# A change to a kernel

A Trainium2 kernel in raw Bass. Each change is traced through the code before it is run; then its result is given, and at the end why.

## The inputs

The reference program's inputs, by name, type and shape:

~~~text
x: float32 [8, 256, 512]
ctx_2048: float32 [8, 256, 512]
mask_Bx1x2048_bf1: bool [8, 1, 512]
mask_1x1xSxS2_fc1: float32 [1, 1, 256, 256]
mask_Bx1xSxS2_ff1: float32 [8, 1, 256, 256]
L0_xattn_Wq: float32 [256, 256]
L0_xattn_bq: float32 [256]
L0_xattn_Wk: float32 [256, 256]
L0_xattn_bk: float32 [256]
L0_xattn_Wv: float32 [256, 256]
L0_xattn_bv: float32 [256]
L1_xattn_ln1_s: float32 [512]
L1_xattn_ln1_b: float32 [512]
L1_xattn_w_qkv: float32 [512, 1536]
L1_xattn_b_qkv: float32 [1536]
L1_xattn_w_ao: float32 [512, 512]
L1_xattn_b_ao: float32 [512]
L1_xattn_ln2_s: float32 [512]
L1_xattn_ln2_b: float32 [512]
L1_xattn_w_q: float32 [512, 512]
L1_xattn_b_q: float32 [512]
L1_xattn_w_kv: float32 [512, 1024]
L1_xattn_b_kv: float32 [1024]
L1_xattn_w_co: float32 [512, 512]
L1_xattn_b_co: float32 [512]
L1_xattn_ln3_s: float32 [512]
L1_xattn_ln3_b: float32 [512]
L1_xattn_w1: float32 [512, 2048]
L1_xattn_b1: float32 [2048]
L1_xattn_w2: float32 [2048, 512]
L1_xattn_b2: float32 [512]
~~~

## The kernel

This version passes the check below. Parts that the changes do not touch are left out, as marked.

~~~python
from contextlib import ExitStack
import numpy as np
import concourse.bass as bass
from concourse import mybir
F32 = mybir.dt.float32
F32R = mybir.dt.float32r
U8 = mybir.dt.uint8
ALU = mybir.AluOpType
ACT = mybir.ActivationFunctionType
AX = mybir.AxisListType.X
P = 128
NB = 8
S = 256
D = 512
NH = 16
SB = S // P
DC = D // P
HG = 4
NG = NH // HG
QD = P // HG
# ... lines 21 to 27 left out
NEVER = 3.0e38
DMA = 16
NEG_LO, IS_LOW, ONE_AT, FAR_AT = range(4)
class Count:
    def __init__(self, sem, per, before=0):
        self.sem, self.per, self.before = sem, per, before
    def at(self, batch, k):
        return batch * self.per + (self.before + k)
    def wait(self, eng, batch, k):
        eng.wait_ge(self.sem, self.at(batch, k))
def every_batch(eng, body):
    body(0, True, False)
    with eng.Fori(1, NB - 1) as batch:
        body(batch, False, False)
    body(NB - 1, False, True)
class Links:
    def __init__(self, eng, sem):
        self.eng, self.sem, self.n, self.base = eng, sem, 0, 0
# ... lines 46 to 67 left out
    at = {0: [("q", 2)], 1: [("k", 2)], 2: [("q", 3)], 3: [("k", 3)], 4: [("v", 1)]}
# ... lines 69 to 73 left out
    index = {name: n for n, name in enumerate(x for step in sorted(at) for x in at[step])}
    return at, index
def layer0(nc, d, g):
    STEPS, UNITS = 32, 16
    at_full, index_full = layer0_items(False)
    at_last, index_last = layer0_items(True)
    A_ITEMS = 5
    X, ident, sel, row, moments = g["X"], g["ident"], g["sel"], g["row"], g["moments"]
    ps = g["ps"]
    SC, PT, OB, IB = 0, 4, 6, 7
    with ExitStack() as ctx:
        def sb(name, shape, dt=F32):
            return ctx.enter_context(nc.sbuf_tensor(name, shape, dt))
        def sem(name):
            return g["whole"].enter_context(nc.semaphore("l0_" + name))
# ... lines 89 to 97 left out
        raw = sb("raw", [P, 2, D])
# ... lines 99 to 130 left out
        s_score = Count(sem("score"), STEPS)
        s_max = Count(sem("max"), STEPS)
        s_exp = Count(sem("exp"), STEPS)
        s_turn = Count(sem("turn"), 2 * STEPS)
# ... lines 135 to 137 left out
        s_item = Count(sem("item"), len(index_full), A_ITEMS)
# ... lines 139 to 141 left out
        s_low = Count(sem("low"), NG)
# ... lines 143 to 153 left out
        def number_of(batch, name, n):
            if n >= 2 or (name, n) == ("v", 1):
                return batch, index_full[(name, n)] + 1
            if isinstance(batch, int) and batch == 0:
                return 0, [("q", 0), ("k", 0), ("q", 1), ("k", 1), ("v", 0)].index((name, n)) + 1 - A_ITEMS
            return batch - 1, index_full[(name, n)] + 1
        def item_at(batch, last, name, n):
            index = index_last if last else index_full
            return index[(name, n)] + 1
        wq, wk, wv = w0[:, :, 0:D], w0[:, :, D:2 * D], w0[:, :, 2 * D:2 * D + S]
        with nc.Block() as block:
            @block.sync
            def _(eng):
# ... lines 167 to 177 left out
                def batch_loads(batch, first, last):
# ... lines 179 to 182 left out
                    for G in range(NG):
# ... lines 184 to 186 left out
                        for k in range(HG):
                            head = HG * (G % 2) + k
                            for j, dst in enumerate((mean_a, second)):
                                src = out_n[QD * k + HD0 * j:QD * k + HD0 * (j + 1), G % 2, :]
# ... lines 191 to 194 left out
            def _(eng):
                def scores(batch, m):
# ... lines 197 to 200 left out
                    for a, b in ((q1, k1), (q2, k2)):
                        for i in range(2):
                            r = slice(QD * (2 * p + i), QD * (2 * p + i + 1))
                            mm = eng.matmul(ps[:, SC + 2 * p + i, :], a[r, G, P * j:P * (j + 1)], b[r, G, :],
                                            start=(a is q1), stop=(a is q2))
                    mm.then_inc(s_score.sem, 1)
                def turn(batch, m):
                    for i in range(2):
                        (s_cpv, s_cpa)[i].wait(eng, batch, m)
                        for c in range(DC):
                            mm = eng.transpose(ps[:, PT + i, P * c:P * (c + 1)], prob[:, m % 2, i, P * c:P * (c + 1)],
                                               ident[:])
                        mm.then_inc(s_turn.sem, 1)
                def pv(batch, u, first):
# ... lines 215 to 221 left out
                    for c in range(DC):
                        for k in range(HG):
                            mm = eng.matmul(ps[QD * k:QD * (k + 1), OB, P * j:P * (j + 1)], v[:, c, HG * G + k, :],
                                            probT[:, u % 2, k, c, :], start=(c == 0), stop=(c == DC - 1))
                    mm.then_inc(s_pv.sem, 1)
                def item(batch, name, n, number):
# ... lines 228 to 230 left out
                    if name in "qk":
                        w, src = (wq, x_in) if name == "q" else (wk, c_in)
                        for c in range(SB):
                            mm = eng.matmul(bank, w[:, c, P * n:P * (n + 1)], src[:, c, :], start=(c == 0), stop=(c == SB - 1))
                    elif name == "v":
                        for t in range(DC):
                            for c in range(SB):
                                mm = eng.matmul(bank[:, P * t:P * (t + 1)], c_in[:, c, P * t:P * (t + 1)],
                                                wv[:, c, P * n:P * (n + 1)], start=(c == 0), stop=(c == SB - 1))
                    elif name == "turn":
                        s_rz.wait(eng, batch, n + 1)
                        for j in range(DC):
                            mm = eng.transpose(ps[0:HG, IB, P * j:P * (j + 1)], rz[:, HG * j:HG * (j + 1)], ident[:])
                    else:
                        mm = eng.matmul(bank, sel[:], rzT[:], start=True, stop=True)
# ... lines 246 to 252 left out
                def batch_steps(batch, first, last):
                    at, index = (at_last, index_last) if last else (at_full, index_full)
                    for m in range(STEPS):
# ... lines 256 to 263 left out
                        for name, n in at.get(m, []):
                            if m == STEPS - 1 and name == "spread":
                                pv(batch, UNITS - 1, first)
                            if m == 17 and name == "q":
                                s_load.wait(eng, batch + 1, 3 * DMA)
# ... lines 269 to 271 left out
            def _(eng):
                def maxima(batch, m):
                    s_score.wait(eng, batch, m + 1)
# ... lines 275 to 296 left out
                def tile(batch, name, n, first, links):
                    if name == "q":
                        s_free.wait(eng, *number_of(batch, name, n))
                        if not first:
                            s_score.wait(eng, batch - 1, 8 * n + 8)
                        links.add(eng.tensor_copy(q_hi[:], raw[:, 0, :]))
                        eng.scalar_tensor_tensor(out=q1[:, n, :], in0=q_hi[:].bitcast(F32), scalar=row[:, NEG_LO:NEG_LO + 1],
                                                 in1=raw[:, 0, :], op0=ALU.mult, op1=ALU.add).then_inc(s_kq.sem, 1)
                    else:
                        s_free.wait(eng, *number_of(batch, name, n))
                        if not first:
                            s_score.wait(eng, batch - 1, 8 * n + 8)
                        eng.tensor_copy(k1[:, n, :], raw[:, 1, :]).then_inc(s_k1.sem, 1)
# ... lines 310 to 312 left out
                def values(batch, hf, first):
                    s_item.wait(eng, *number_of(batch, "v", hf))
                    if not first:
                        s_pv.wait(eng, batch - 1, 8 * hf + 8)
                        s_gv.wait(eng, batch - 1, hf + 1)
                    half = slice(NH // 2 * hf, NH // 2 * (hf + 1))
                    eng.tensor_tensor(v[:, :, half, 0:HD0],
                                      ps[:, IB, :].rearrange("p (c h e) -> p c h e", c=DC, e=HD0),
                                      bv0[:, P * hf:P * (hf + 1)].rearrange("p (h e) -> p h e", e=HD0)[:, None, :, :]
                                      .broadcast_to([P, DC, NH // 2, HD0]), ALU.add).then_inc(s_free.sem, 1)
                links = Links(eng, s_link)
                links.start(0)
                eng.wait_ge(s_set, 6 * DMA)
                links.add(eng.tensor_scalar(b0[:, 0, :], b0[:, 0, :], float(HD0) ** -0.5, None, ALU.mult))
                eng.memset(cnt[:], 0.0).then_inc(s_v0, 1)
                s_load.wait(eng, 0, 3 * DMA)
# ... lines 329 to 337 left out
                def batch_steps(batch, first, last, links):
                    for m in range(STEPS):
# ... lines 340 to 347 left out
                        eng.tensor_copy(probT[:, u % 2, 2 * (m % 2), :, :].rearrange("p c q -> p (c q)"),
                                        ps[:, PT, :]).then_inc(s_cpv.sem, 1)
                        if m % 8 == 7:
                            G = m // 8
                            s_exp.wait(eng, batch, m + 1)
                            if G:
                                s_item.wait(eng, batch, item_at(batch, last, "turn", G - 1))
                            elif not first:
                                s_item.wait(eng, batch - 1, index_full[("turn", NG - 1)] + 1)
                            eng.reciprocal(rz[:], z[:, G % 2, :, :].rearrange("p j h -> p (j h)")).then_inc(s_rz.sem, 1)
                        if (m % 8 == 1 and m > 1) or m == STEPS - 1:
                            G = (m - 1) // 8 if m == STEPS - 1 else m // 8 - 1
                            s_free.wait(eng, batch, item_at(batch, last, "spread", G))
                            s_pv.wait(eng, batch, 4 * G + 4)
                            if G >= 2:
                                s_re[G % 2].wait(eng, batch, 8 * DMA)
                            elif not first:
                                s_re[G % 2].wait(eng, batch - 1, 2 * 8 * DMA)
                            eng.tensor_tensor(out_n[:, G % 2, :], ps[:, OB, :], rz_wide[:], ALU.mult).then_inc(s_norm.sem, 1)
                        if m in (1, 2, 3, 4):
                            tile(batch, "qk"[(m + 1) % 2], 2 + (m - 1) // 2, first, links)
# ... lines 369 to 379 left out
                        if m == 17 and not last:
                            s_load.wait(eng, batch + 1, 3 * DMA)
# ... lines 382 to 385 left out
                            tile(batch + 1, "qk"[m % 2], (m - 18) // 2, False, links)
# ... lines 387 to 391 left out
                def finish_norm(batch, links):
                    s_fin_a.wait(eng, batch, 1)
                    links.add(eng.reciprocal(x_rstd[:], x_rstd[:]))
                    for h in range(SB):
                        ins = eng.tensor_scalar(X[:, batch, h, :], X[:, batch, h, :], x_mean[:, h:h + 1],
                                                x_rstd[:, h:h + 1], ALU.subtract, ALU.mult)
                    ins.then_inc(s_fin_v.sem, 1)
# ... lines 399 to 405 left out
                finish_variance(NB - 1)
                finish_norm(NB - 1, links)
                finish_mask(NB - 1, links)
            @block.scalar
            def _(eng):
                def probabilities(batch, m):
                    G, j, p = m // 8, m // 2 % 4, m % 2
                    s_max.wait(eng, batch, m + 1)
                    for i in range(2):
                        ins = eng.activation(prob[:, m % 2, i, :], ps[:, SC + 2 * p + i, :], ACT.Exp,
                                             bias=nmax[:, m % 4, i:i + 1],
                                             accum_out=z[:, G % 2, j, 2 * p + i:2 * p + i + 1])
                    ins.then_inc(s_exp.sem, 1)
                def take(batch, name, n, first, number):
                    s_item.wait(eng, batch, number + 1)
                    own = batch + 1 if n < 2 and name in "qkv" else batch
                    if name in "qk":
                        k = 0 if name == "q" else 1
                        if not (first and n == 0):
                            s_kq.wait(eng, own, 2 * n + k - 1)
                            s_gkq.wait(eng, own, 2 * n + k - 1)
                        eng.activation(raw[:, k, :], ps[:, IB, :], ACT.Identity, bias=b0[:, k, n:n + 1],
                                       scale=(float(HD0) ** -0.5 if k == 0 else 1.0)).then_inc(s_free.sem, 1)
                    elif name == "turn":
                        eng.activation(rzT[:], ps[0:HG, IB, :], ACT.Copy).then_inc(s_free.sem, 1)
                    elif name == "spread":
                        if not (first and n == 0):
                            s_norm.wait(eng, batch, n)
                        eng.activation(rz_wide[:], ps[:, IB, :], ACT.Copy).then_inc(s_free.sem, 1)
                eng.wait_ge(s_v0, 1)
                for n, (name, tile) in enumerate((("q", 0), ("k", 0), ("q", 1), ("k", 1))):
                    s_item.wait(eng, 0, n + 1 - A_ITEMS)
# ... lines 438 to 441 left out
                    eng.activation(raw[:, k, :], ps[:, IB, :], ACT.Identity, bias=b0[:, k, tile:tile + 1],
# ... lines 443 to 448 left out
                def batch_steps(batch, first, last):
                    at, index = (at_last, index_last) if last else (at_full, index_full)
                    for m in range(STEPS):
# ... lines 452 to 455 left out
                        elif not last:
# ... lines 457 to 460 left out
                        eng.activation(probT[:, u % 2, 2 * (m % 2) + 1, :, :].rearrange("p c q -> p (c q)"),
                                       ps[:, PT + 1, :], ACT.Copy).then_inc(s_cpa.sem, 1)
                        for name, n in at.get(m, []):
                            if name != "v":
                                take(batch, name, n, first and m < 8, index[(name, n)])
                        if not first and m == 9:
                            finish_roots(batch - 1)
                every_batch(eng, batch_steps)
                finish_roots(NB - 1)
            @block.gpsimd
            def _(eng):
                def parts(batch, name, n, first):
                    if name == "q":
                        if not first:
                            s_score.wait(eng, batch - 1, 8 * n + 8)
                        s_free.wait(eng, *number_of(batch, name, n))
                        low, one = (row[:, k:k + 1].broadcast_to([P, D]) for k in (IS_LOW, ONE_AT))
                        eng.tensor_tensor(q_low[:], raw[:, 0, :], low, ALU.mult).then_inc(s_low.sem, 1)
                        s_low.wait(eng, batch, n + 1)
                        eng.tensor_tensor(q2[:, n, :], q_low[:], one, ALU.add).then_inc(s_gkq.sem, 1)
                    else:
# ... lines 482 to 484 left out
                        eng.tensor_tensor(k_rest[:], raw[:, 1, :], k1[:, n, :].bitcast(F32), ALU.subtract)\
                           .then_inc(s_gkq.sem, 1)
                def squares(batch, hf):
                    s_free.wait(eng, *number_of(batch, "v", hf))
                    half = slice(NH // 2 * hf, NH // 2 * (hf + 1))
                    vv = v[:, :, half, 0:HD0]
                    eng.tensor_tensor(v[:, :, half, HD0:2 * HD0], vv, vv, ALU.mult).then_inc(s_gv.sem, 1)
                def finish_a(batch):
                    for by_parity in s_re:
                        by_parity.wait(eng, batch, NG // 2 * 8 * DMA)
                    eng.tensor_tensor(std_a[:], mean_a[:], mean_a[:], ALU.mult).then_inc(s_g, 1)
                    eng.wait_ge(s_g, 2 * batch + 1)
                    eng.tensor_tensor(std_a[:], second[:], std_a[:], ALU.subtract).then_inc(s_fin_g.sem, 1)
                def finish_b(batch):
                    eng.wait_ge(s_set, 6 * DMA)
# ... lines 500 to 502 left out
                    eng.wait_ge(s_set, 6 * DMA)
# ... lines 504 to 506 left out
                eng.wait_ge(s_set, 6 * DMA)
# ... lines 508 to 510 left out
                def batch_parts(batch, first, last):
                    for name, n in (("q", 2), ("k", 2), ("q", 3), ("k", 3)):
                        parts(batch, name, n, first)
                    squares(batch, 1)
                    if not first:
                        finish_a(batch - 1)
                        finish_b(batch - 1)
                    if not last:
                        for name, n in (("q", 0), ("k", 0), ("q", 1), ("k", 1)):
                            parts(batch + 1, name, n, False)
                        squares(batch + 1, 0)
                every_batch(eng, batch_parts)
# ... lines 523 to 531 stand in the diff
    return at
def attention(nc, d, g, which):
# ... lines 534 to 540 stand in the diff
    b_v, b_o = g["b_row"][:, 2 * layer, :], g["b_row"][:, 2 * layer + 1, :]
    SC, PT, OB, IB = 0, 4, 6, 7
    NM = NB if cross else 1
    SCALE = float(HD1) ** -0.5
    def items_of(first, last):
        at = {m: [x for x in names if not (first and x[0] == "out")] for m, names in layer1_items(last).items()}
# ... lines 547 to 553 stand in the diff
        def sem(name):
            return g["whole"].enter_context(nc.semaphore(f"{which}_{name}"))
        mask = sb("mask", [P, NM, SB, S])
        off = sb("off", [P, SB, S])
# ... lines 558 to 565 stand in the diff
        prob = sb("prob", [P, 2, 2, S])
        probT = sb("probT", [P, 2, HG, SB, P])
        z = sb("z", [P, 2, SB, HG])
        rz = sb("rz", [P, SB * HG])
        rzT = sb("rzT", [HG, S])
        rz_wide = sb("rz_wide", [P, S])
        heads = sb("heads", [P, NG, S])
        part = sb("part", [P, D])
        six = sb("six", [P, 6])
        two = sb("two", [P, 2])
# ... lines 576 to 578 left out
        s_ctx = Count(sem("ctx"), DMA)
        s_t = Count(sem("t"), STEPS)
        s_var = sem("var")
        s_root = sem("root")
        s_xn = Count(sem("xn"), SB)
        s_score = Count(sem("score"), STEPS)
        s_max = Count(sem("max"), STEPS)
        s_exp = Count(sem("exp"), STEPS)
        s_turn = Count(sem("turn"), STEPS)
        s_cpv = Count(sem("cpv"), STEPS // 4)
        s_cpa = Count(sem("cpa"), STEPS - STEPS // 4)
        s_pv = Count(sem("pv"), UNITS)
        s_item = Count(sem("item"), len(full_index), BEFORE - FIRST_SHORT)
# ... lines 592 to 597 stand in the diff
        LINKS, LINKS0 = 40, 10
        def index_of(first, last):
            index = items_of(first, last)[1]
            return {x: n + (FIRST_SHORT if first else 0) for x, n in index.items()}
        def number_of(batch, name, n):
            if name == "out":
# ... lines 604 to 610 stand in the diff
            if isinstance(batch, int) and batch == 0:
                return 0, ahead.index((name, n)) + 1 - (BEFORE - FIRST_SHORT)
            if isinstance(batch, int) and batch == 1:
                return 0, index_of(True, False)[(name, n)] + 1
            return batch - 1, full_index[(name, n)] + 1
# ... lines 616 to 622 stand in the diff
        with nc.Block() as block:
            @block.sync
            def _(eng):
                if cross:
                    eng.dma_start(ctxT[:], d["ctxT"][0].rearrange("(c p) s -> p c s", p=P)).then_inc(s_ctx.sem, DMA)
                for n in range(NM):
                    src = (d["mask_cross"][n] if cross else d["mask_self"][n]).rearrange("a (j p) k -> p (a j) k", p=P)
                    eng.dma_start(mask[:, n, :, :], src).then_inc(s_in, DMA)
                if not cross:
# ... lines 632 to 644 stand in the diff
                        eng.dma_start(w2[:, 4 * c:4 * c + 3, :], d["w2"][:, 4 * c:4 * c + 3, :]).then_inc(s_w2, DMA)
                    s_item.wait(eng, *number_of(NB - 1, "out", 1))
                    for c in range(DC):
                        eng.dma_start(w2[:, 4 * c + 3, :], d["w2"][:, 4 * c + 3, :]).then_inc(s_w2, DMA)
                    eng.wait_ge(s_w2, 8 * DMA)
                eng.wait_ge(s_w, DMA)
            @block.tensor
            def _(eng):
# ... lines 653 to 665 stand in the diff
                        copied(eng, batch, m - 2)
                    else:
                        copied(eng, batch, -1)
                    for i in range(2):
                        for c in range(SB):
                            k = SB * i + c
                            mm = eng.transpose(ps[:, PT + m % 2, P * k:P * (k + 1)], prob[:, m % 2, i, P * c:P * (c + 1)],
                                               ident[:])
                    mm.then_inc(s_turn.sem, 1)
                def pv(batch, u, first):
                    T, j = u // 2, u % 2
                    copied(eng, batch, 2 * u + 1)
                    if u % 4 == 0:
                        s_free.wait(eng, *number_of(batch, "v", u // 4))
                    if j == 0 and not (first and u == 0):
                        s_norm.wait(eng, batch, T)
                    for c in range(SB):
                        for k in range(HG):
                            mm = eng.matmul(ps[QD * k:QD * (k + 1), OB, P * j:P * (j + 1)],
                                            v[:, c, QD * (HG * T + k):QD * (HG * T + k + 1)], probT[:, u % 2, k, c, :],
                                            start=(c == 0), stop=(c == SB - 1))
                    mm.then_inc(s_pv.sem, 1)
                def item(batch, name, n, own):
                    where, number = number_of(own, name, n)
                    if not (name == "x" and isinstance(own, int) and own == 0 and n == 0):
                        s_free.wait(eng, where, number - 1)
                    bank = ps[:, IB, :]
                    if name == "x":
                        s_xn.wait(eng, own, SB)
                        for c in range(2):
                            for s in range(SB):
                                mm = eng.transpose(bank[:, S * c + P * s:S * c + P * (s + 1)],
                                                   xn[:, s, P * (2 * n + c):P * (2 * n + c + 1)], ident[:])
                    elif name in "qk":
                        wt, src = (wq, xT) if name == "q" else (wk, ctxT if cross else xT)
                        if cross and name == "k" and n == 0:
                            s_ctx.wait(eng, own, DMA)
                        for T in range(2):
                            for c in range(DC):
                                mm = eng.matmul(bank[:, S * T:S * (T + 1)], wt[:, c, P * (2 * n + T):P * (2 * n + T + 1)],
                                                src[:, c, :], start=(c == 0), stop=(c == DC - 1))
                    elif name == "v":
                        src = ctxT if cross else xT
                        for s in range(SB):
                            for c in range(DC):
                                mm = eng.matmul(bank[:, S * s:S * (s + 1)], src[:, c, P * s:P * (s + 1)],
                                                wv[:, c, S * n:S * (n + 1)], start=(c == 0), stop=(c == DC - 1))
                    elif name == "out":
                        if n == 0:
                            s_norm.wait(eng, own, NG)
                        for T in range(NG):
                            mm = eng.matmul(bank, heads[:, T, P * n:P * (n + 1)], wo[:, T, :], start=(T == 0), stop=(T == NG - 1))
                    elif name == "turn":
                        s_rz.wait(eng, own, n + 1)
                        for j in range(SB):
                            mm = eng.transpose(ps[0:HG, IB, P * j:P * (j + 1)], rz[:, HG * j:HG * (j + 1)], ident[:])
                    else:
                        mm = eng.matmul(bank[:, 0:S], sel[:], rzT[:], start=True, stop=True)
                    mm.then_inc(s_item.sem, 1)
                for name, n in ahead:
# ... lines 726 to 728 left out
                def batch_steps(batch, first, last):
                    at, _ = items_of(first, last)
                    for m in range(STEPS):
# ... lines 732 to 734 left out
                        elif not last:
                            scores(batch + 1, m + 2 - STEPS)
                        turn(batch, m)
                        if m % 2 == 0 and m:
                            pv(batch, m // 2 - 1, first)
                        for name, n in at.get(m, []):
                            if m == STEPS - 1 and name == "spread":
                                pv(batch, UNITS - 1, first)
                            item(batch, name, n, owner(batch, name, n))
                every_batch(eng, batch_steps)
                item(None, "out", 0, NB - 1)
                item(None, "out", 1, NB - 1)
            @block.vector
            def _(eng):
                def mask_off(batch, links):
                    n = batch if cross else 0
                    links.add(eng.tensor_scalar(off[:], mask[:, n, :, :], -1.0, 1.0, ALU.mult, ALU.add))
                    links.add(eng.tensor_scalar(off[:], off[:], OFF, None, ALU.mult))
                def maxima(batch, m):
                    i, j = m % 2, m // 2 % 2
                    s_score.wait(eng, batch, m + 1)
                    n = batch if cross else 0
                    eng.scalar_tensor_tensor(out=t[:, i, :, :], in0=ps[:, SC + 2 * i:SC + 2 * i + 2, 0:S], scalar=-SCALE,
                                             in1=mask[:, n, j, :][:, None, :].broadcast_to([P, 2, S]),
                                             op0=ALU.mult, op1=ALU.mult).then_inc(s_t.sem, 1)
                    eng.wait_ge(s_in, NM * DMA)
                    s_t.wait(eng, batch, m + 1)
                    for k in range(2):
                        ins = eng.tensor_tensor_reduce(t[:, i, k, :], t[:, i, k, :], off[:, j, :], 1.0, NEVER,
                                                       ALU.add, ALU.min, nmax[:, m % 4, k:k + 1])
                    ins.then_inc(s_max.sem, 1)
                def layer_norm(batch):
# ... lines 767 to 778 stand in the diff
                        s_pv.wait(eng, batch - 1, 4 * n + 4)
                    eng.tensor_tensor(v[:, :, S * n:S * (n + 1)], ps[:, IB, :].rearrange("p (s e) -> p s e", s=SB),
                                      b_v[:, S * n:S * (n + 1)][:, None, :].broadcast_to([P, SB, S]), ALU.add)\
                       .then_inc(s_free.sem, 1)
                def residual(batch, s, links):
                    s_item.wait(eng, *number_of(batch, "out", s))
                    eng.tensor_tensor(part[:], ps[:, IB, :], b_o, ALU.add).then_inc(s_free.sem, 1)
                    s_free.wait(eng, *number_of(batch, "out", s))
                    links.add(eng.tensor_tensor(part[:], X[:, batch, s, :], part[:], ALU.add))
                    keep_rows(eng, links, g, batch, s, part[:], six, two)
                links = Links(eng, s_link)
# ... lines 790 to 797 stand in the diff
                maxima(0, 0)
                maxima(0, 1)
                eng.sem_inc(s_link, LINKS0 - links.n)
                def batch_steps(batch, first, last, links):
                    for m in range(STEPS):
                        u, T = m // 2, m // 4
                        if m + 2 < STEPS:
                            maxima(batch, m + 2)
                        elif not last:
                            if m + 2 == STEPS and cross:
# ... lines 808 to 810 left out
                        if m % 4 == 0:
# ... lines 812 to 814 left out
                            eng.tensor_copy(probT[:, u % 2, 2 * (m % 2):2 * (m % 2) + 2, :, :]
                                            .rearrange("p h c q -> p (h c q)"), ps[:, PT + m % 2, :]).then_inc(s_cpv.sem, 1)
                        if m % 4 == 3:
                            s_exp.wait(eng, batch, m + 1)
                            if T:
                                s_item.wait(eng, *number_of(batch, "turn", T - 1))
                            elif not first:
                                s_item.wait(eng, *number_of(batch - 1, "turn", NG - 1))
                            eng.reciprocal(rz[:], z[:, T % 2, :, :].rearrange("p j h -> p (j h)")).then_inc(s_rz.sem, 1)
                        if (m % 4 == 1 and m > 1) or m == STEPS - 1:
                            G = NG - 1 if m == STEPS - 1 else T - 1
                            s_free.wait(eng, *number_of(batch, "spread", G))
                            s_pv.wait(eng, batch, 2 * G + 2)
# ... lines 828 to 845 stand in the diff
                for s in range(SB):
                    residual(NB - 1, s, links)
            @block.scalar
            def _(eng):
                def probabilities(batch, m):
                    T, j, p = m // 4, m // 2 % 2, m % 2
                    s_max.wait(eng, batch, m + 1)
                    for i in range(2):
                        ins = eng.activation(prob[:, m % 2, i, :], t[:, p, i, :], ACT.Exp, scale=-1.0,
                                             bias=nmax[:, m % 4, i:i + 1],
                                             accum_out=z[:, T % 2, j, 2 * p + i:2 * p + i + 1])
                    ins.then_inc(s_exp.sem, 1)
                def take(own, name, n, first):
                    s_item.wait(eng, *number_of(own, name, n))
                    if name == "x":
                        for c in range(2):
                            ins = eng.activation(xT[:, 2 * n + c, :], ps[:, IB, S * c:S * (c + 1)], ACT.Identity,
                                                 bias=g["gb"][:, layer, 1, 2 * n + c:2 * n + c + 1],
# ... lines 864 to 874 stand in the diff
                    else:
                        if not (first and n == 0):
                            s_norm.wait(eng, own, n)
                        ins = eng.activation(rz_wide[:], ps[:, IB, 0:S], ACT.Copy)
# ... lines 879 to 885 stand in the diff
                    at, _ = items_of(first, last)
                    for m in range(STEPS):
                        u = m // 2
                        s_turn.wait(eng, batch, m)
                        if m + 1 < STEPS:
                            probabilities(batch, m + 1)
                        elif not last:
                            probabilities(batch + 1, 0)
                        if m % 4:
                            s_turn.wait(eng, batch, m + 1)
                            if not (first and u < 2):
                                s_pv.wait(eng, batch, u - 1)
                            eng.activation(probT[:, u % 2, 2 * (m % 2):2 * (m % 2) + 2, :, :]
                                           .rearrange("p h c q -> p (h c q)"), ps[:, PT + m % 2, :], ACT.Copy)\
                               .then_inc(s_cpa.sem, 1)
                        for name, n in at.get(m, []):
                            if name not in ("v", "out"):
                                take(owner(batch, name, n), name, n, first and name == "spread")
# ... lines 904 to 925 stand in the diff
    links.add(eng.reciprocal(g["rstd"][:], g["rstd"][:]))
def mlp(nc, d, g):
    X, ident, moments, rstd, ps = g["X"], g["ident"], g["moments"], g["rstd"], g["ps"]
    w1 = g["w_self"]
    w2 = g["w_cross"][:].rearrange("p c (q n) -> p (c q) n", n=D)
    NI = FC // 2
    RING = 4
    XB, HB, YB = 0, 2, 4
    with ExitStack() as ctx:
        def sb(name, shape, dt=F32):
            return ctx.enter_context(nc.sbuf_tensor("mlp_" + name, shape, dt))
        def sem(name):
            return g["whole"].enter_context(nc.semaphore("mlp_" + name))
        xn = sb("xn", [P, SB, D])
        xT = sb("xT", [P, DC, S])
        h = sb("h", [P, RING, 2, S])
# ... lines 942 to 952 left out
        s_out = Count(sem("out"), SB * DMA)
        with nc.Block() as block:
            @block.tensor
            def _(eng):
                def turn(batch, n, first):
# ... lines 958 to 960 left out
                    for c in range(2):
                        for s in range(SB):
                            mm = eng.transpose(ps[:, XB + n, S * c + P * s:S * c + P * (s + 1)],
                                               xn[:, s, P * (2 * n + c):P * (2 * n + c + 1)], ident[:])
                    mm.then_inc(s_xt.sem, 1)
                def hidden(batch, n, first):
# ... lines 967 to 970 left out
                    for i in range(2):
                        for c in range(DC):
                            mm = eng.matmul(ps[:, HB + n % 2, S * i:S * (i + 1)], w1[:, c, P * (2 * n + i):P * (2 * n + i + 1)],
                                            xT[:, c, :], start=(c == 0), stop=(c == DC - 1))
                    mm.then_inc(s_h.sem, 1)
                def output(batch, n, first):
# ... lines 977 to 979 left out
                    for i in range(2):
                        for s in range(SB):
                            mm = eng.matmul(ps[:, YB + s, :], h[:, n % RING, i, P * s:P * (s + 1)], w2[:, 2 * n + i, :],
                                            start=(n == 0 and i == 0), stop=(n == NI - 1 and i == 1))
                    mm.then_inc(s_y.sem, 1)
                turn(0, 0, True)
                turn(0, 1, True)
                def batch_items(batch, first, last):
# ... lines 988 to 991 left out
                    if not last:
                        turn(batch + 1, 0, False)
                        turn(batch + 1, 1, False)
                    output(batch, NI - 1, first)
                every_batch(eng, batch_items)
            @block.scalar
            def _(eng):
                def take_x(batch, first):
                    if not first:
                        s_h.wait(eng, batch - 1, NI)
                    for n in range(2):
                        s_xt.wait(eng, batch, n + 1)
                        for c in range(2):
                            ins = eng.activation(xT[:, 2 * n + c, :], ps[:, XB + n, S * c:S * (c + 1)], ACT.Identity,
                                                 bias=g["gb"][:, 2, 1, 2 * n + c:2 * n + c + 1],
                                                 scale=g["gb"][:, 2, 0, 2 * n + c:2 * n + c + 1])
                        ins.then_inc(s_x.sem, 1)
# ... lines 1009 to 1011 left out
                def batch_items(batch, first, last):
                    for n in range(NI):
# ... lines 1014 to 1016 left out
                        for i in range(2):
                            ins = eng.activation(h[:, n % RING, i, :], ps[:, HB + n % 2, S * i:S * (i + 1)],
                                                 ACT.Gelu_apprx_tanh, bias=g["b1"][:, 2 * n + i:2 * n + i + 1])
                        ins.then_inc(s_gelu.sem, 1)
                    if not last:
                        take_x(batch + 1, False)
                every_batch(eng, batch_items)
            @block.vector
            def _(eng):
                def layer_norm(batch):
                    for s in range(SB):
                        eng.tensor_scalar(xn[:, s, :], X[:, batch, s, :], moments[:, batch, s, 0:1],
                                          rstd[:, batch, s:s + 1], ALU.subtract, ALU.mult).then_inc(s_xn.sem, 1)
# ... lines 1030 to 1032 left out
                layer_norm(0)
                def batch_items(batch, first, last):
                    if not last:
                        s_xt.wait(eng, batch, 2)
                        layer_norm(batch + 1)
# ... lines 1038 to 1040 left out
                    for s in range(SB):
                        eng.tensor_tensor(part[:, s, :], ps[:, YB + s, :], g["b_row"][:, 4, :], ALU.add)\
                           .then_inc(s_part.sem, 1)
                    if not first:
                        s_out.wait(eng, batch - 1, SB * DMA)
# ... lines 1046 to 1050 left out
            def _(eng):
                def batch_out(batch, first, last):
                    for s in range(SB):
                        s_res.wait(eng, batch, s + 1)
                        eng.dma_start(d["out"][batch].rearrange("(s p) n -> p s n", p=P)[:, s, :], res[:, s, :])\
                           .then_inc(s_out.sem, DMA)
                every_batch(eng, batch_out)
                s_out.wait(eng, NB - 1, SB * DMA)
def build(nc, d):
    with ExitStack() as ctx:
        def sb(name, shape, dt=F32):
            return ctx.enter_context(nc.sbuf_tensor(name, shape, dt))
        g = {
# ... lines 1064 to 1075 left out
            "ps": ctx.enter_context(nc.psum_tensor("ps", [P, 8, 512], F32)),
# ... lines 1077 to 1133 left out
~~~

## The check

Each version is built for the chip and then run in the instruction-level simulator with its race detector on. The run must end, and the outputs must be finite and agree with the reference within bounds. A version can fail by a data race, a semaphore race, a deadlock, NaN or inf, wrong values, a read of memory that it has not written, or a refusal by the build. The simulator fills memory that was never written with NaN and refuses most reads of bytes that still belong to an earlier tile. The race detector takes semaphore waits and drains, with what follows from them, as order. Queue order serves between TensorE's matmuls and transposes, except in the row-tile case below; on another engine it does not order a compute instruction's write after an earlier compute instruction's read, whatever the distance. It also counts as data races, when nothing orders them, two engines on one PSUM bank and 32-partition quadrant, reads included; two matmuls from different row tiles of one tiling mode into one bank and quadrant; and two Pool instructions in which different Q7 cores both read or both write the same 16 partitions, the cores being counted from each operand's start partition. A wait on an engine's compute instruction covers its earlier compute instructions. Most reads of SBUF or PSUM bytes last written under another tensor's name are refused, padding included.

## Change 1, to the kernel above

~~~diff
--- before.py
+++ after.py
@@ -523,9 +523,10 @@
                 finish_a(NB - 1)
                 finish_b(NB - 1)
 def layer1_items(last):
-    at = {0: [("q", 1)], 1: [("k", 1)], 2: [("out", 0)], 3: [("out", 1)], 4: [("v", 1)]}
+    at = {0: [("v", 1)], 1: [], 2: [("out", 0)], 3: [("out", 1)]}
     if not last:
-        at.update({5: [("x", 0)], 6: [("x", 1)], 7: [("q", 0)], 9: [("k", 0)], 10: [("v", 0)]})
+        at.update({1: [("x", 0), ("x", 1)], 5: [("q", 0)], 6: [("k", 0)], 9: [("v", 0)], 11: [("q", 1)],
+                   14: [("k", 1)]})
     for T in range(NG):
         at.setdefault(4 * T + 3, []).append(("turn", T))
         at.setdefault(min(4 * T + 4, 15), []).append(("spread", T))
@@ -534,7 +535,8 @@
     cross = which == "cross"
     layer = 1 if cross else 0
     STEPS, UNITS = 16, 8
-    BEFORE = 5
+    BEFORE = 7
+    COPIES = 3 * HG
     X, ident, sel, moments, rstd, ps = g["X"], g["ident"], g["sel"], g["moments"], g["rstd"], g["ps"]
     w = g["w_cross"] if cross else g["w_self"]
     wq, wk, wv, wo = (w[:, :, D * k:D * (k + 1)] for k in range(4))
@@ -547,7 +549,7 @@
         return at, {x: n for n, x in enumerate(x for m in sorted(at) for x in at[m])}
     full, full_index = items_of(False, False)
     FIRST_SHORT = 2
-    ahead = [("x", 0), ("x", 1), ("q", 0), ("k", 0), ("v", 0)]
+    ahead = [("x", 0), ("x", 1), ("q", 0), ("k", 0), ("q", 1), ("k", 1), ("v", 0)]
     with ExitStack() as ctx:
         def sb(name, shape, dt=F32):
             return ctx.enter_context(nc.sbuf_tensor(f"{which}_{name}", shape, dt))
@@ -558,8 +560,10 @@
         ctxT = sb("ctxT", [P, DC, S]) if cross else None
         xn = sb("xn", [P, SB, D])
         xT = sb("xT", [P, DC, S])
-        raw = sb("raw", [P, 2, 2, S])
-        qh, ql, kh, kl = (sb(n, [P, NG, S], F32R) for n in ("qh", "ql", "kh", "kl"))
+        low = sb("low", [P, 2, 2, S], F32R)
+        high = sb("high", [P, 2, 2, S], F32R)
+        q_stack = sb("q_stack", [3 * QD, HG, NG, S], F32R)
+        k_stack = sb("k_stack", [3 * QD, HG, NG, S], F32R)
         v = sb("v", [P, SB, D])
         t = sb("t", [P, 2, 2, S])
         nmax = sb("nmax", [P, 4, 2])
@@ -592,6 +596,7 @@
         s_free = Count(sem("free"), len(full_index), BEFORE - FIRST_SHORT)
         s_hi = Count(sem("hi"), 4)
         s_lo = Count(sem("lo"), 4)
+        s_stack = {(name, n): Count(sem(f"stack_{name}{n}"), COPIES * DMA) for name in "qk" for n in range(2)}
         s_rz = Count(sem("rz"), NG)
         s_norm = Count(sem("norm"), NG)
         s_link = sem("link")
@@ -604,7 +609,7 @@
                 if isinstance(batch, int) and batch == NB - 1:
                     return NB - 1, len(index_of(False, True)) + n + 1
                 return batch + 1, full_index[(name, n)] + 1
-            if n == 1 and name != "x" or name in ("turn", "spread"):
+            if (name, n) == ("v", 1) or name in ("turn", "spread"):
                 if isinstance(batch, int):
                     return batch, index_of(batch == 0, batch == NB - 1)[(name, n)] + 1
                 return batch, full_index[(name, n)] + 1
@@ -616,7 +621,7 @@
         def owner(batch, name, n):
             if name == "out":
                 return batch - 1
-            return batch + 1 if name == "x" or (name in "qkv" and n == 0) else batch
+            return batch if (name, n) == ("v", 1) or name in ("turn", "spread") else batch + 1
         def copied(eng, batch, m):
             s_cpv.wait(eng, batch, m // 4 + 1)
             s_cpa.wait(eng, batch, m - m // 4)
@@ -632,13 +637,30 @@
                     eng.dma_start(g["w_cross"][:], d["w_cross"]).then_inc(s_w, DMA)
                 else:
                     eng.dma_start(g["w_self"][:], d["w1"]).then_inc(s_w, DMA)
+                def stack(batch, name, n, first):
+                    k = 0 if name == "q" else 1
+                    s_lo.wait(eng, batch, 2 * n + 1 + k)
+                    if not first:
+                        s_score.wait(eng, batch - 1, 8 * n + 8)
+                    dst = (q_stack, k_stack)[k]
+                    for a, src in enumerate((high, low, high) if name == "q" else (high, high, low)):
+                        for h in range(HG):
+                            eng.dma_start(dst[QD * a:QD * (a + 1), h, 2 * n:2 * n + 2, :].bitcast(F32),
+                                          src[QD * h:QD * (h + 1), k, :, :].bitcast(F32)).then_inc(s_stack[name, n].sem, DMA)
+                for n in range(2):
+                    stack(0, "q", n, True)
+                    stack(0, "k", n, True)
                 def batch_loads(batch, first, last):
                     if not last:
-                        s_item.wait(eng, *number_of(batch, "v", 1))
-                        eng.dma_start(ctxT[:], d["ctxT"][batch + 1].rearrange("(c p) s -> p c s", p=P))\
-                           .then_inc(s_ctx.sem, DMA)
+                        if cross:
+                            s_item.wait(eng, *number_of(batch, "v", 1))
+                            eng.dma_start(ctxT[:], d["ctxT"][batch + 1].rearrange("(c p) s -> p c s", p=P))\
+                               .then_inc(s_ctx.sem, DMA)
+                        for n in range(2):
+                            stack(batch + 1, "q", n, False)
+                            stack(batch + 1, "k", n, False)
+                every_batch(eng, batch_loads)
                 if cross:
-                    every_batch(eng, batch_loads)
                     w2 = g["w_cross"][:].rearrange("p c (q n) -> p (c q) n", n=D)
                     s_item.wait(eng, *number_of(NB - 1, "v", 1))
                     for c in range(DC):
@@ -653,13 +675,11 @@
                 def scores(batch, m):
                     T, j, p = m // 4, m // 2 % 2, m % 2
                     if m % 8 == 0:
-                        s_hi.wait(eng, batch, 2 * (m // 8) + 2)
-                        s_lo.wait(eng, batch, 2 * (m // 8) + 2)
-                    for n, (a, b) in enumerate(((qh, kh), (qh, kl), (ql, kh))):
-                        for i in range(2):
-                            r = slice(QD * (2 * p + i), QD * (2 * p + i + 1))
-                            mm = eng.matmul(ps[:, SC + 2 * p + i, 0:S], a[r, T, P * j:P * (j + 1)], b[r, T, :],
-                                            start=(n == 0), stop=(n == 2))
+                        for name in "qk":
+                            s_stack[name, m // 8].wait(eng, batch, COPIES * DMA)
+                    for i in range(2):
+                        mm = eng.matmul(ps[:, SC + 2 * p + i, 0:S], q_stack[:, 2 * p + i, T, P * j:P * (j + 1)],
+                                        k_stack[:, 2 * p + i, T, :], start=True, stop=True)
                     mm.then_inc(s_score.sem, 1)
                 def turn(batch, m):
                     if m >= 2:
@@ -767,12 +787,10 @@
                     for s in range(SB):
                         eng.tensor_scalar(xn[:, s, :], X[:, batch, s, :], moments[:, batch, s, 0:1],
                                           rstd[:, batch, s:s + 1], ALU.subtract, ALU.mult).then_inc(s_xn.sem, 1)
-                def high(batch, name, n, first):
+                def high_parts(batch, name, n):
                     k = 0 if name == "q" else 1
                     s_free.wait(eng, *number_of(batch, name, n))
-                    if not first:
-                        s_score.wait(eng, batch - 1, 8 * n + 8)
-                    eng.tensor_copy((qh, kh)[k][:, 2 * n:2 * n + 2, :], raw[:, k, :, :]).then_inc(s_hi.sem, 1)
+                    eng.tensor_copy(high[:, k, :, :], low[:, k, :, :].bitcast(F32)).then_inc(s_hi.sem, 1)
                 def values(batch, n, first):
                     s_item.wait(eng, *number_of(batch, "v", n))
                     if not first:
@@ -790,8 +808,9 @@
                 links.start(0)
                 roots_of_variances(eng, g, s_var, s_root, links)
                 layer_norm(0)
-                high(0, "q", 0, True)
-                high(0, "k", 0, True)
+                for n in range(2):
+                    high_parts(0, "q", n)
+                    high_parts(0, "k", n)
                 values(0, 0, True)
                 eng.wait_ge(s_in, NM * DMA)
                 mask_off(0, links)
@@ -828,18 +847,16 @@
                             if G == 0 and not first:
                                 s_item.wait(eng, *number_of(batch - 1, "out", 1))
                             eng.tensor_tensor(heads[:, G, :], ps[:, OB, 0:S], rz_wide[:], ALU.mult).then_inc(s_norm.sem, 1)
-                        if m in (0, 1):
-                            high(batch, "qk"[m], 1, first)
+                        if m == 0 and not last:
+                            s_item.wait(eng, *number_of(batch, "x", 1))
+                            layer_norm(batch + 1)
+                        if m == 1:
+                            values(batch, 1, first)
                         if m in (2, 3) and not first:
                             residual(batch - 1, m - 2, links)
-                        if m == 4:
-                            values(batch, 1, first)
-                            if not last:
-                                s_item.wait(eng, *number_of(batch, "x", 1))
-                                layer_norm(batch + 1)
-                        if m in (8, 10) and not last:
-                            high(batch + 1, "qk"[m // 2 - 4], 0, False)
-                        if m == 11 and not last:
+                        if m in (6, 7, 12, 15) and not last:
+                            high_parts(batch + 1, "qkqk"[(6, 7, 12, 15).index(m)], m // 8)
+                        if m == 10 and not last:
                             values(batch + 1, 0, False)
                 linked_batches(eng, s_link, batch_steps, LINKS0, LINKS)
                 links.start(NB * LINKS + LINKS0)
@@ -864,11 +881,12 @@
                                                  scale=g["gb"][:, layer, 0, 2 * n + c:2 * n + c + 1])
                     elif name in "qk":
                         k = 0 if name == "q" else 1
-                        if not (n == 0 and first):
-                            s_hi.wait(eng, own, 2 * n + k - 1)
-                            s_lo.wait(eng, own, 2 * n + k - 1)
+                        if n:
+                            s_stack[name, 0].wait(eng, own, COPIES * DMA)
+                        elif not first:
+                            s_stack[name, 1].wait(eng, own - 1, COPIES * DMA)
                         for T in range(2):
-                            ins = eng.activation(raw[:, k, T, :], ps[:, IB, S * T:S * (T + 1)], ACT.Identity,
+                            ins = eng.activation(low[:, k, T, :].bitcast(F32), ps[:, IB, S * T:S * (T + 1)], ACT.Identity,
                                                  bias=g["b_feat"][:, 2 * layer + k, 2 * n + T:2 * n + T + 1])
                     elif name == "turn":
                         ins = eng.activation(rzT[:], ps[0:HG, IB, 0:S], ACT.Copy)
@@ -879,7 +897,7 @@
                     ins.then_inc(s_free.sem, 1)
                 eng.wait_ge(s_var, 1)
                 eng.activation(rstd[:], rstd[:], ACT.Sqrt).then_inc(s_root, 1)
-                for name, n in ahead[:4]:
+                for name, n in ahead[:6]:
                     take(0, name, n, True)
                 probabilities(0, 0)
                 def batch_steps(batch, first, last):
@@ -904,22 +922,15 @@
                 every_batch(eng, batch_steps)
             @block.gpsimd
             def _(eng):
-                def low(batch, name, n, first):
-                    k = 0 if name == "q" else 1
-                    s_hi.wait(eng, batch, 2 * n + 1 + k)
-                    hi, lo = ((qh, ql), (kh, kl))[k]
-                    half = slice(2 * n, 2 * n + 2)
-                    eng.tensor_tensor(lo[:, half, :], raw[:, k, :, :], hi[:, half, :].bitcast(F32), ALU.subtract)\
-                       .then_inc(s_lo.sem, 1)
-                low(0, "q", 0, True)
-                low(0, "k", 0, True)
-                def batch_parts(batch, first, last):
-                    low(batch, "q", 1, first)
-                    low(batch, "k", 1, first)
-                    if not last:
-                        low(batch + 1, "q", 0, False)
-                        low(batch + 1, "k", 0, False)
-                every_batch(eng, batch_parts)
+                def low_parts(batch):
+                    for n in range(2):
+                        for k in range(2):
+                            s_hi.wait(eng, batch, 2 * n + 1 + k)
+                            eng.tensor_tensor(low[:, k, :, :], low[:, k, :, :].bitcast(F32), high[:, k, :, :].bitcast(F32),
+                                              ALU.subtract).then_inc(s_lo.sem, 1)
+                low_parts(0)
+                with eng.Fori(1, NB) as batch:
+                    low_parts(batch)
 def roots_of_variances(eng, g, s_var, s_root, links):
     eng.tensor_scalar(g["rstd"][:], g["moments"][:, :, :, 1], EPS, None, ALU.add).then_inc(s_var, 1)
     eng.wait_ge(s_root, 1)
~~~

### Trace

1. The hunks in order.
 - `layer1_items`: v1 goes to step 0, x0/x1 to step 1, q0/k0/v0 to 5/6/9, q1/k1 to 11/14. Touches `s_item`, `s_free`, bank 7 (`IB`).
 - `BEFORE = 7`, `COPIES = 12`, and `ahead` has seven entries.
 - `raw`, `qh`, `ql`, `kh`, `kl` become `low`, `high` [128,2,2,256] and `q_stack`, `k_stack` [96,4,4,256].
 - Four semaphores `s_stack` are added.
 - `number_of` and `owner` treat q1/k1 as prepared one batch ahead.
 - Sync gains `stack` (12 DMAs per name and half), and `every_batch` now runs for both kinds.
 - `scores` makes one K=96 matmul per head from the stacks.
 - Vector: `high_parts`, with layer norm, values and high parts at new steps.
 - Scalar: `take` writes `low` and waits on `s_stack`; six takes are ahead.
 - GpSimd: `low_parts` subtracts in place.

2. The item numbering. The full order of `layer1_items(False)` is v1=0, x0=1, x1=2, out0=3, out1=4, turn0=5, spread0=6, q0=7, k0=8, turn1=9, spread1=10, v0=11, q1=12, turn2=13, spread2=14, k1=15, turn3=16, spread3=17, so per=18. The base is BEFORE−FIRST_SHORT=5. Batch 0 has 7 ahead items plus 16 (no outs), 23 in all; batch 1 number 1 is 18+5+1=24. The base agrees.

3. Do numbers still hold for batch 0, where x now stands before the outs? `index_of(True, False)` gives x1 = 2+2 = 4, number 5, value 10. `item` at batch 0 calls `number_of(1, "x", 1)`, and the int 1 takes the special branch, giving 10. For later own batches `batch - 1, full_index` is a full batch. q0 in batch 0 is 5+2=7, equal to full. These agree.

4. The layer norm's wait, `number_of(batch, "x", 1)`, in a register loop with batch 1 gives (0, 3), value 8, while x1 of batch 1 completed at value 10. Is `xn` then overwritten too early? Vector has by then run `high_parts(1, "k", 1)` at step 15 of batch 0. That waited on `s_free` of k1, which scalar raised after `s_item` of k1, issued by TensorE after x1. The skill page on TensorE has matmuls complete in program order. The write is ordered although the count is low.

5. Operands and engines. The stacks start at partition 0 with 96 rows. Each DMA moves [32,2,256] from partitions 32h to partitions 32a, dim 0 alone carrying partitions. Both sides are bitcast to F32, so no cast is asked of the SP queue. The products are high·high, low·high, high·low, as in the removed three-matmul chain, with contraction over 96 rows. `start=True, stop=True` suits a single matmul. All 96 rows are written by a=0..2 before `s_stack` reaches 192.

6. Is `low` or `high` rewritten while DMAs read it? For n=1, `take` waits `s_stack[name, 0]` at 192 of its own batch. For n=0 it waits `s_stack[name, 1]` of the previous batch. Each full count covers all 12 DMAs, per the Trainium skill's page on DMA, which says only the full increments mean that data landed. `high_parts` follows through `s_free`. `low_parts` follows `s_hi`, and `stack` follows `s_lo`. Stack rows are rewritten only after `s_score(batch-1, 8n+8)`. Closed by these waits.

7. Middle-batch progress. TensorE step 0 issues v1; vector finishes layer norm at step 0 and values at step 1. TensorE then runs x0 and x1, and scalar takes both at step 1. Here v1 has already read `xT`. Out0 at step 2 has number 4 and waits for three frees: v1, x0, x1, all supplied. The q0 take at 5 and high part at 6, k0 at 6 and 7, v0 at 9 and 10, q1 at 11 and 12, k1 at 14 and 15 chain forward. Stack half 1 waits for 16 scores, the last issued at step 13. No cycle appears here.

8. Space: the stacks add 32 KiB, `low`/`high` 8 KiB, and 20 KiB goes away, so growth is 20 KiB per partition. The globals' declarations are left out, so the total cannot be formed; no refusal follows from the print.

9. The last batch. `layer1_items(True)` has no x, q, k or v0: v1=0, out0=1, out1=2, then turns and spreads, 11 items. The outs are numbered by `return batch + 1, full_index[(name, n)] + 1` unless batch is NB−1. Does the full index fit this shorter batch? At batch 7 (int), `owner` gives 6 for out0, and `number_of(6, "out", 0)` returns (7, 3+1) = (7, 4). The true number is 2. In the old table q1, k1, out0, out1 opened both tables, so the two agreed; moving x0 and x1 ahead of the outs breaks that.

10. Values by hand. Frees before batch 7: 23 + 6·18 = 131, also 7·18+5. After v1 in batch 7, `s_free` is 132. TensorE at step 2 runs `s_free.wait(eng, where, number - 1)`, waiting for 131+3 = 134. Can anything else raise it by two? Every `s_free` increment answers an `s_item`: scalar's `take` waits for its item, and vector's `values` and `residual` do too. After v1 the next item is out0 itself, held behind this wait. `s_free` stays at 132.

11. What other engines do then: vector's `residual(6, 0)` at step 3 at the latest waits `s_item` at 131+4 = 135, while the count is 132. TensorE issues nothing more, so scalar and vector also stop. The final `item(None, "out", ...)` numbers, 12 and 13, are consistent but never reached.

12. Weighing. The riskiest reuse of buffers closes through full `s_stack` counts, and the low layer-norm count is covered by a later wait. The out wait in the last batch is certain on every schedule, in whichever attention layer runs first. The forecast is a hang: TensorE waits for 134 on `s_free`, which stands at 132.

Verdict before the run: it deadlocks (chance of passing: 3 in 100).

### Result

The version deadlocked.

~~~text
DeadlockException: Deadlock detected!
simulate(): machine quiescent with 11 timeline(s) still parked — deadlock:
  Core 0: PE waits for ACT, ACT waits for PE.
  The program has branches, so an instruction said to be still to come may never run.
  Core 0: PE is stuck at I-6478 (EventSemaphore, just before kernel.py:737): self_free (Sem144) is 132 and must be >= 134. ACT I-7877 (Activation, kernel.py:892) would add 1, but comes 2 instructions after I-7874, where ACT is stuck; 11 more instructions would add to it.
  Core 0: ACT is stuck at I-7874 (EventSemaphore, just before kernel.py:916): self_turn (Sem139) is 115 and must be >= 116. PE I-6491 (Matmult, kernel.py:692) would add 1, but comes 11 instructions after I-6478, where PE is stuck; 12 more instructions would add to it.
  Core 0: DVE is stuck at I-7286 (TensorTensor, kernel.py:803): self_item (Sem143) is 132 and must be >= 135. PE I-6482 (Matmult, kernel.py:737) would add 1, but comes 4 instructions after I-6478, wh
~~~

## Trying a fix

Steps 9 to 11 found this: PE's 134 on `self_free` and DVE's 135 on `self_item` are full-table `out` numbers. The last table needs 132 and 133. `number_of`, shared by `item`, `residual` and the `heads` guard, must use that table for owner NB-2.

~~~diff
--- before.py
+++ after.py
@@ -609,4 +609,6 @@
                 if isinstance(batch, int) and batch == NB - 1:
                     return NB - 1, len(index_of(False, True)) + n + 1
+                if isinstance(batch, int) and batch == NB - 2:
+                    return NB - 1, index_of(False, True)[(name, n)] + 1
                 return batch + 1, full_index[(name, n)] + 1
             if (name, n) == ("v", 1) or name in ("turn", "spread"):
~~~

Out0 and out1 of owner 6 become numbers 2 and 3, so PE waits for 132 on `s_free`, which v1 supplies. The branch needs vector's last batch to be a Python integer; `linked_batches` is left out, but the shorter table's turn numbers already need that. No memory or semaphore is added. The cross layer, with its early `ctxT` load, has not run yet and could hide a second fault, though its printed waits close. Chance of passing: 88 in 100.

The patched version passed the check.

The run confirms that the last batch now ends in both attention layers with agreeing values; the patched version was not run on a chip. The patch cures the fault: it corrects a number and adds no wait, and it gives up no part of the change and no overlap. That `linked_batches` hands vector an integer last batch was inferred from the turn numbers; the run agrees with it.

## Why change 1 failed

An item's number must agree with the table of the batch in which it is issued, not of the batch that owns it, unless it is only too low and another wait covers it, as with the layer-norm count, or it is too high and the count is still reached without the waiting engine going on. Before the change `full_index` served `out` in the last batch only because both tables opened alike.

The first wait cannot be met on any schedule, so a chip would hang too (not run); the Trainium skill's page on debugging hangs lists unsatisfiable semaphore waits as a cause.

The trace in hindsight. The forecast was right. Steps 9 and 10 decided it. Step 12 is wrong that the low layer-norm count "is covered by a later wait": by step 4 the wait that covers it, in `high_parts(1, "k", 1)`, comes earlier in vector's program. Step 12 left open "whichever attention layer runs first"; the message names the `self` semaphores. Step 8 could not form the space total because the globals' declarations are left out; the build did reach simulation. The stop in batch 7 did not test the rest of the last batch or the cross layer; the patched version ran both and passed.

To carry over. When a change reorders a table of items that has variants for some batches, such as the first or the last, recompute each item's number in every variant, above all for an item that belongs to one batch but is issued in the next, and compare it with what the numbering function returns.
